# A change to a kernel

A Trainium2 kernel in raw Bass. Each change is traced through the code before it is run; then its result is given, and at the end why.

## The kernel

This version passes the check below. Parts that the changes do not touch are left out, as marked.

~~~python
import math
from contextlib import ExitStack
import concourse.bass as bass
from concourse import mybir
F32 = mybir.dt.float32
BF16 = mybir.dt.bfloat16
I32 = mybir.dt.int32
U32 = mybir.dt.uint32
U16 = mybir.dt.uint16
F32R = mybir.dt.float32r
ALU = mybir.AluOpType
ACT = mybir.ActivationFunctionType
AX = mybir.AxisListType
P = 125
D = 256
KC = D // 128
HEADS = 8
DH = D // HEADS
EPS = 1e-5
FAR = -1.0e30
ds = bass.ds
class Kit:
    def __init__(self, nc, ctx, stage):
        self.nc, self.ctx, self.stage, self.sems, self.unraised = nc, ctx, stage, [], []
        ctx.callback(self.clear)
    def start(self):
        engines = (self.nc.sync, self.nc.scalar, self.nc.vector, self.nc.tensor, self.nc.gpsimd)
        for i, sem in enumerate(self.sems):
            if not any(sem is s for s in self.unraised):
                engines[i % len(engines)].sem_inc(sem, 1)
        self.nc.all_engine_barrier()
        return self.ctx.enter_context(self.nc.Block())
    def clear(self):
        if self.sems:
            self.nc.clear_and_free_semaphores(self.sems)
            self.nc.all_engine_barrier()
    def sb(self, name, shape, dt=F32):
        return self.ctx.enter_context(self.nc.sbuf_tensor(f"{self.stage}_{name}", shape, dt))
    def share(self, *groups):
        sizes = [sum(shape if name is None else 4 * math.prod(shape[1:]) for name, shape in group) for group in groups]
        made = []
        for group, size in zip(groups, sizes):
            whole = [*group, (None, max(sizes) - size)]
            with ExitStack() as part:
                ctx = part if group is not groups[-1] else self.ctx
                took = [ctx.enter_context(self.nc.sbuf_tensor(f"{self.stage}_{name or f'gap{len(made)}_{i}'}", shape if name else [128, shape // 4], F32))
                        for i, (name, shape) in enumerate(whole) if name or shape]
                made.append([t for t, (name, _) in zip(took, [x for x in whole if x[0] or x[1]]) if name])
        return made
    def ps(self, name, shape, dt=F32):
        return self.ctx.enter_context(self.nc.psum_tensor(f"{self.stage}_{name}", shape, dt))
    def sem(self, name):
        self.sems.append(self.nc.alloc_semaphore(f"{self.stage}_{name}"))
        return self.sems[-1]
    def gather_sem(self, name):
        self.unraised.append(self.sem(name))
        return self.sems[-1]
def seen(count):
    return count + 1
class Chain:
    def __init__(self, eng, sem):
        self.eng, self.sem, self.base, self.n = eng, sem, 0, 0
    def at(self, base):
        self.base, self.n = base, 0
    def step(self, ins):
        ins.then_inc(self.sem, 1)
        self.n += 1
    def after(self):
        self.eng.wait_ge(self.sem, seen(self.base + self.n))
    def link(self, ins):
        self.step(ins)
        self.after()
def rsqrt_eps(dve, chain, out, var, tmp):
    v, t = tmp
    chain.link(dve.tensor_scalar(v, var, EPS, None, ALU.add))
    chain.link(dve.tensor_scalar(t.bitcast(I32), v.bitcast(I32), 1, None, ALU.arith_shift_right))
    chain.link(dve.tensor_scalar(out.bitcast(I32), t.bitcast(I32), -1.0, float(0x5F3759DF), ALU.mult, ALU.add))
    for _ in range(3):
        chain.link(dve.tensor_tensor(t, out, out, ALU.mult))
        chain.link(dve.tensor_tensor(t, t, v, ALU.mult))
        chain.link(dve.tensor_scalar(t, t, -0.5, 1.5, ALU.mult, ALU.add))
        if _ < 2:
            chain.link(dve.tensor_tensor(out, out, t, ALU.mult))
    chain.link(dve.tensor_tensor(out, out, t, ALU.mult))
RSQRT_STEPS = 15
AGGREGATE_STEPS = 6
def aggregate_stats(dve, chain, mean, var, stats, size):
    even, odd, dev_even, dev_odd = stats[:, :, 1], stats[:, :, 4], stats[:, :, 2], stats[:, :, 5]
    chain.step(dve.tensor_tensor(mean, even, odd, ALU.add))
    chain.step(dve.tensor_tensor(var, even, odd, ALU.subtract))
    chain.link(dve.tensor_tensor(dev_even, dev_even, dev_odd, ALU.add))
    chain.step(dve.tensor_scalar(mean, mean, 0.5, None, ALU.mult))
    chain.link(dve.scalar_tensor_tensor(out=var, in0=var, scalar=0.25, in1=var, op0=ALU.mult, op1=ALU.mult))
    chain.link(dve.scalar_tensor_tensor(out=var, in0=dev_even, scalar=1.0 / size, in1=var, op0=ALU.mult, op1=ALU.add))
def wait_apart(eng, sem, value, passed):
    eng.wait_ge(sem, value)
    eng.sem_inc(passed, 1)
def split_high(dve, high, whole):
    return dve.tensor_copy(high.bitcast(F32R), whole)
def split_rest(dve, rest, whole, high):
    return dve.tensor_tensor(rest.bitcast(F32R), whole, high, ALU.subtract)
def product_of_parts(pe, out, lhs, rhs, start, stop):
    order = ((0, 0), (0, 1), (1, 0))
    for i, (a, b) in enumerate(order):
        last = pe.matmul(out, lhs[a].bitcast(F32R), rhs[b].bitcast(F32R), start=start and i == 0, stop=stop and i == len(order) - 1)
    return last
HALVES = (slice(0, 112), slice(112, P))
def in_halves(eng, out, in_, sem):
    for part in HALVES:
        eng.dma_start(out[part], in_[part]).then_inc(sem, 16)
# ... lines 111 to 241 stand in the diff
        self.b = k % 2
        count = lambda k: layer * (n_groups // 2 + (k % 2 == 0) * (n_groups % 2)) + (k // 2) + j
        self.m = count(k)
def pipeline(eng, layer, n_groups, steps):
    depth = max(lag for lag, _ in steps)
    def turn(k, j):
        for lag, f in steps:
            g = k - lag
            if isinstance(j, int) and not 0 <= g < n_groups:
                continue
            f(Group(g + 2 * j, j, g, layer, n_groups))
    pairs = (n_groups - depth) // 2
    for k in range(depth):
        turn(k, 0)
    with eng.Fori(0, pairs, 1) as j:
        turn(depth, j)
        turn(depth + 1, j)
    for k in range(depth + 2 * pairs, n_groups + depth):
        turn(k, 0)
def mix(nc, io, dram, keep, NT):
    N = io["x"].shape[0]
    L, _, FF = io["L0_mix_W1"].shape
    NG = NT // 2
    T2 = 2 * P
    FC = FF // 128
    SCALE = float(DH) ** -0.25
    uses = (NG // 2 + NG % 2, NG // 2)
# ... lines 269 to 275 stand in the diff
            [("w1_high", [128, KC, FF]), ("w1_rest", [128, KC, FF]), ("w2_high", [128, FC, D]), ("w2_rest", [128, FC, D]),
             ("uT_high", [128, 2, FC, T2]), (None, at_w1), ("uT_rest", [128, 2, FC, T2]), (None, 4 * (4 * KC * FF // 2 - 2 * FC * T2)),
             ("hT_rest", [128, 2, KC, T2])])
        kT_all = big[:].rearrange("p t d -> p (t d)")[:, 0:KC * N].rearrange("p (k n) -> p k n", k=KC)
        extra = big[0:P]
        wq, wk, wv, wo = (k.sb(n, [128, KC, D]) for n in ("wq", "wk", "wv", "wo"))
# ... lines 282 to 288 stand in the diff
        xhat = k.sb("xhat", [P, 2, 2, D])
        hT = k.sb("hT", [128, 2, KC, T2])
        kexp = k.sb("kexp", [128, 2, KC, T2])
        kt = k.sb("kt", [P, 2, 2, D])
        vt = k.sb("vt", [P, 2, 2, D])
        kmaxs, ksums = k.sb("kmaxs", [128, KC, NG]), k.sb("ksums", [128, KC, NG])
# ... lines 295 to 309 left out
        ps = [k.ps(f"ps{i}", [128, 512]) for i in range(8)]
        def tok(bank):
            return bank[0:P, :].rearrange("p (t d) -> p t d", t=2)
        def feat(bank):
            return bank[:, 0:KC * T2].rearrange("p (k n) -> p k n", k=KC)
# ... lines 315 to 321 stand in the diff
        xhat_ready, xT_in_psum, hT_ready, h_stored = pair("xhat_ready"), pair("xT_in_psum"), pair("hT_ready"), pair("h_stored")
        k_in_psum, kmax_taken, k_copied = pair("k_in_psum"), pair("kmax_taken"), pair("k_copied")
        kbias_ready = k.sem("kbias_ready")
# ... lines 325 to 331 left out
        down_in_psum, down_taken = pair("down_in_psum"), pair("down_taken")
        bias_added = k.sem("bias_added")
        w_high_done, w_split = k.sem("w_high_done"), k.sem("w_split")
# ... lines 335 to 354 stand in the diff
                for i, name in enumerate(("ln1_g", "ln1_b")):
                    sp.dma_start(ln[:, i, :], io[f"L0_mix_{name}"][ds(l, 1)].rearrange("l (k p) -> p (l k)", p=128),
                                 allow_slow_non_contiguous=True).then_inc(wa_loaded, 16)
                sp.dma_start(bo[:], io["L0_mix_bo"][ds(l, 1)][None].broadcast_to([128, 1, D])).then_inc(wa_loaded, 16)
            def load_feed(l):
                for i, name in enumerate(("ln2_g", "ln2_b")):
                    sp.dma_start(ln[:, 2 + i, :], io[f"L0_mix_{name}"][ds(l, 1)].rearrange("l (k p) -> p (l k)", p=128),
                                 allow_slow_non_contiguous=True).then_inc(wb_loaded, 16)
                sp.dma_start(w1[:], io["L0_mix_W1"][ds(l, 1)].rearrange("l (k p) n -> p (l k) n", p=128)).then_inc(wb_loaded, 16)
                sp.dma_start(w2[:], io["L0_mix_W2"][ds(l, 1)].rearrange("l (k p) n -> p (l k) n", p=128)).then_inc(wb_loaded, 16)
                sp.dma_start(b2[:], io["L0_mix_b2"][ds(l, 1)][None].broadcast_to([P, 1, D])).then_inc(wb_loaded, 16)
                sp.dma_start(b1[:], io["L0_mix_b1"][ds(l, 1)].rearrange("l (k p) -> p (l k)", p=128),
                             allow_slow_non_contiguous=True).then_inc(wb_loaded, 16)
            def layer(l):
                wait_apart(sp, res2_done, seen(l * (NG * 2)), passed_sp)
                load_feed(l)
                def store_h(g):
                    wait_apart(sp, hT_ready[g.b], seen(g.m + 1), passed_sp)
                    sp.dma_start(dram["hT"][ds(g.i, 1)].rearrange("g p k n -> p (g k) n"), hT[:, g.b]).then_inc(h_stored[g.b], 16)
# ... lines 374 to 376 left out
                def load_h(g):
                    wait_apart(sp, v_in_psum[g.b], seen(g.m), passed_sp)
                    wait_apart(sp, q_in_psum[g.b], seen(l * uses[g.b]), passed_sp)
                    sp.dma_start(hL[:, g.b], dram["hT"][ds(g.i, 1)].rearrange("g p k n -> p (g k) n")).then_inc(h_loaded[g.b], 16)
                pipeline(sp, l, NG, [(0, load_h)])
                def load_h2(g):
                    wait_apart(sp, q_in_psum[g.b], seen(g.m), passed_sp)
                    wait_apart(sp, v_in_psum[g.b], seen((l + 1) * uses[g.b]), passed_sp)
                    sp.dma_start(hL[:, g.b], dram["hT"][ds(g.i, 1)].rearrange("g p k n -> p (g k) n")).then_inc(h_loaded2[g.b], 16)
# ... lines 386 to 400 left out
            in_halves(sp, dram["mix_out"].rearrange("(t p) d -> p t d", p=P), X, mix_stored)
            sp.wait_ge(mix_stored, seen(32))
        @block.gpsimd
        def _(pool):
# ... lines 405 to 407 left out
            pool.affine_select(out=same_head[:], in_=same_head[:], compare_op=ALU.is_ge, fill=0.0,
                               base=0, pattern=[[-DH, 4], [0, DH]], channel_multiplier=1).then_inc(const_ready, 1)
            pool.wait_ge(const_ready, seen(3))
# ... lines 411 to 417 stand in the diff
                if r:
                    pool.wait_ge(gathered[b], r * (16 * GC))
                    pool.wait_ge(got_stored[b], r * 16)
                    pool.wait_ge(got_a_ready, seen(f - GB + 1))
                for c in range(GC):
                    e = f * GC + c
                    pool.indirect_dma_start(got[:, b, c, :], None, dram["node_rows"],
                                            bass.IndirectOffsetOnAxis(ap=ie[:, e:e + 1], axis=0)).then_inc(gathered[b], 16)
            def store(f):
# ... lines 427 to 430 left out
                pool.dma_start(edge_rows[:, f * GC:(f + 1) * GC, :], got[:, b]).then_inc(got_stored[b], 16)
# ... lines 432 to 451 left out
        def layer_norm_stats(dve, chain, g):
            for t in range(2):
# ... lines 454 to 466 stand in the diff
                chain.at(dve.snap(l * per_layer))
                dve.wait_ge(res2_done, seen(l * (2 * NG)))
                aggregate_stats(dve, chain, mean[:, :, 0], var[:], stats, D)
                rsqrt_eps(dve, chain, rstd[:, :, 0], var[:], (rtmp[:, 0, :], rtmp[:, 1, :]))
                def norm(ready, done):
                    def f(g):
                        dve.wait_ge(done[g.b], seen(g.m))
                        for t in range(2):
                            last = dve.tensor_scalar(xhat[:, g.b, t:t + 1, :], X[:, ds(2 * g.i + t, 1), :], mean[:, ds(2 * g.i + t, 1), 0],
                                                     rstd[:, ds(2 * g.i + t, 1), 0], ALU.subtract, ALU.mult)
                        last.then_inc(ready[g.b], 1)
                    return f
                def key_max(g):
                    dve.wait_ge(k_copied[g.b], seen(g.m + 1))
                    dve.tensor_reduce(kmaxs[:, :, ds(g.i, 1)], kT_all[:, :, ds(g.i * T2, T2)], AX.X, ALU.max).then_inc(kmax_taken[g.b], 1)
# ... lines 482 to 488 left out
                def take_k(g):
                    dve.wait_ge(kx_in_psum[g.b], seen(g.m + 1))
                    dve.wait_ge(ctx_done[g.b], seen(g.m))
                    dve.tensor_copy(kt[:, g.b], tok(ps[g.b])).then_inc(k_ready[g.b], 1)
# ... lines 493 to 508 left out
                dve.tensor_tensor(wm[:], wm[:], bo[:].broadcast_to([128, KC, D]), ALU.add).then_inc(wm_ready, 1)
                def per_head(ap):
                    return ap.rearrange("p t (h e) -> p (t h) e", e=DH)
                def largest(g):
                    dve.wait_ge(q_in_psum[g.b], seen(g.m + 1))
                    dve.tensor_reduce(qmax[:], per_head(tok(ps[g.b])), AX.X, ALU.max).then_inc(q_max_taken[g.b], 1)
                def shift(g):
                    dve.wait_ge(q_max_taken[g.b], seen(g.m + 1))
                    dve.wait_ge(q_exped[g.b], seen(g.m))
                    dve.tensor_tensor(per_head(qs[:, g.b]), per_head(tok(ps[g.b])), qmax[:, :, None].broadcast_to([P, 2 * HEADS, DH]),
                                      ALU.subtract).then_inc(q_shifted[g.b], 1)
                def total(g):
                    dve.wait_ge(q_exped[g.b], seen(g.m + 1))
                    dve.tensor_reduce(qsum[:], per_head(qe[:, g.b]), AX.X, ALU.add).then_inc(q_summed[g.b], 1)
# ... lines 523 to 525 left out
                def normalise(g):
                    dve.wait_ge(q_inverted[g.b], seen(g.m + 1))
                    dve.tensor_tensor(per_head(qe[:, g.b]), per_head(qe[:, g.b]), qrec[:, :, None].broadcast_to([P, 2 * HEADS, DH]),
                                      ALU.mult).then_inc(q_ready[g.b], 1)
                def residual(banks, ready, taken, bias, sem):
                    def f(g):
                        c = Chain(dve, sem)
# ... lines 533 to 535 left out
                        dve.tensor_tensor(rows, tok(ps[banks + g.b]), rows, ALU.add).then_inc(taken[g.b], 1)
                        if bias is None:
                            wait_apart(dve, taken[g.b], seen(g.m + 1), passed_dve)
                        else:
                            dve.wait_ge(taken[g.b], seen(g.m + 1))
                            dve.tensor_tensor(rows, rows, bias[:].broadcast_to([P, 2, D]), ALU.add).then_inc(bias_added, 1)
                            wait_apart(dve, bias_added, seen(l * NG + g.i + 1), passed_dve)
# ... lines 543 to 545 left out
                dve.wait_ge(res1_done, seen((l + 1) * (2 * NG)))
# ... lines 547 to 562 left out
                def split_u(g):
# ... lines 564 to 567 left out
                    def rest(f):
                        dve.wait_ge(u_high_done[f], seen(n + 1))
                        pair_f = slice(2 * f, 2 * f + 2)
# ... lines 571 to 573 left out
                    for f in range(1, FC // 2):
                        high(f)
# ... lines 576 to 582 stand in the diff
        def _(pe):
            ident = keep["ident"]
            pe.wait_ge(const_ready, seen(4))
            with pe.Fori(0, L, 1) as l:
# ... lines 587 to 589 left out
                def to_features(bank, src):
                    for kc in range(KC):
                        for t in range(2):
                            last = pe.transpose(feat(bank)[:, kc, t * P:(t + 1) * P], src[:, t, kc * 128:(kc + 1) * 128], ident[0:P, 0:P])
# ... lines 594 to 600 left out
                for f in range(FC // 2):
                    pe.wait_ge(gelu_done[f], seen(l * NG))
                pe.wait_ge(wa_loaded, seen((l + 1) * (16 * 7)))
                def x_transposes(g):
                    pe.wait_ge(xhat_ready[g.b], seen(g.m + 1))
                    pe.wait_ge(hT_ready[g.b], seen(g.m))
                    to_features(ps[g.b], xhat[:, g.b]).then_inc(xT_in_psum[g.b], 1)
# ... lines 608 to 620 left out
                def kv(g):
# ... lines 622 to 629 left out
                    by_node(ps[2 + g.b], hL[:, g.b], wv).then_inc(v_in_psum[g.b], 1)
# ... lines 631 to 646 left out
                def q_transposes(g):
                    pe.wait_ge(q_ready[g.b], seen(g.m + 1))
                    pe.wait_ge(qT_ready[g.b], seen(g.m))
                    to_features(ps[2 + g.b], qe[:, g.b]).then_inc(qT_in_psum[g.b], 1)
                def queries(g):
                    pe.wait_ge(h_loaded2[g.b], seen((g.m + 1) * 16))
                    pe.wait_ge(q_shifted[g.b], seen(g.m))
                    by_node(ps[g.b], hL[:, g.b], wq).then_inc(q_in_psum[g.b], 1)
                def attend(g):
# ... lines 656 to 658 left out
                    by_node(ps[6 + g.b], qT[:, g.b], wm).then_inc(attn_in_psum[g.b], 1)
# ... lines 660 to 664 left out
                def x1_transposes(g):
                    pe.wait_ge(xhat2_ready[g.b], seen(g.m + 1))
                    pe.wait_ge(h2T_ready[g.b], seen(g.m))
                    to_features(ps[g.b], xhat[:, g.b]).then_inc(x1T_in_psum[g.b], 1)
# ... lines 669 to 693 left out
        def _(act):
            with act.Fori(0, L, 1) as l:
# ... lines 696 to 699 left out
                for f in range(FC // 2):
                    act.wait_ge(up_in_psum[f], seen(l * NG))
                all_of(down_in_psum, l)
                def take_hT(which, in_psum, done, ready):
                    def f(g):
                        act.wait_ge(in_psum[g.b], seen(g.m + 1))
                        done(g)
                        for kc in range(KC):
                            last = act.activation(hT[:, g.b, kc, :], feat(ps[g.b])[:, kc, :], ACT.Identity,
                                                  bias=ln[:, which + 1, kc:kc + 1], scale=ln[:, which, kc:kc + 1])
# ... lines 710 to 714 left out
                def copy_k(g):
                    act.wait_ge(k_in_psum[g.b], seen(g.m + 1))
                    act.activation(kT_all[:, :, ds(g.i * T2, T2)], feat(ps[2 + g.b]), ACT.Copy).then_inc(k_copied[g.b], 1)
# ... lines 718 to 728 left out
                def take_v(g):
                    act.wait_ge(v_in_psum[g.b], seen(g.m + 1))
                    act.wait_ge(ctx_done[g.b], seen(g.m))
                    act.activation(vt[:, g.b], tok(ps[2 + g.b]), ACT.Copy).then_inc(v_ready[g.b], 1)
# ... lines 733 to 735 left out
                def take_qT(g):
                    act.wait_ge(qT_in_psum[g.b], seen(g.m + 1))
                    act.wait_ge(attn_in_psum[g.b], seen(g.m))
                    act.activation(qT[:, g.b], feat(ps[2 + g.b]), ACT.Copy).then_inc(qT_ready[g.b], 1)
                def exp_q(g):
                    act.wait_ge(q_shifted[g.b], seen(g.m + 1))
                    act.wait_ge(qT_in_psum[g.b], seen(g.m))
                    act.activation(qe[:, g.b], qs[:, g.b], ACT.Exp, scale=SCALE).then_inc(q_exped[g.b], 1)
# ... lines 744 to 760 left out
def segments(nc, io, dram, keep, NT, plan_steps):
    N = io["x"].shape[0]
    E = io["src"].shape[0]
# ... lines 764 to 766 left out
    SP_ = 110
    SC = plan_steps // SP_
    with ExitStack() as ctx:
# ... lines 770 to 795 left out
        step = k.sb("step", [SP_, SC])
# ... lines 797 to 865 left out
        def _(dve):
# ... lines 867 to 931 left out
            a_node = keep["a_node"]
# ... lines 933 to 945 left out
def aggregate(nc, io, dram, keep, NT, plan_steps):
    W = D + HEADS
    R = 4
    with ExitStack() as ctx:
# ... lines 950 to 968 left out
        ident_ready, dst_loaded, rows_loaded = k.sem("ident_ready"), ring("dst_loaded"), ring("rows_loaded")
# ... lines 970 to 979 left out
        def in_turns(eng, parts):
# ... lines 981 to 983 left out
            def turns(i, j, n):
# ... lines 985 to 988 left out
                for b in range(n):
                    for (lag, f, field), to in zip(parts, regs):
                        step = i + b - lag
# ... lines 992 to 1023 left out
            dve.tensor_tensor(z_own[:], keep["a_node"][:, :, 0:HEADS], keep["a_node"][:, :, HEADS:], ALU.add).then_inc(z_own_done, 1)
# ... lines 1025 to 1029 left out
            dve.tensor_copy(ident_bf[:], keep["ident"][:]).then_inc(ident_ready, 1)
# ... lines 1031 to 1061 left out
            def transposes(r, b):
                pe.wait_ge(sel_bf_ready[b], seen(r + 1))
                pe.wait_ge(*before(selT_ready, r, b, 2))
                for c in range(4):
                    last = pe.transpose(ps_selT[b % 2][:, c, :], sel_bf[:, b, c, :], ident_bf[:])
                last.then_inc(selT_in_psum[b], 1)
# ... lines 1068 to 1102 left out
def combine_and_route(nc, io, dram, keep, NT, CAP, SLOTS):
    N = io["x"].shape[0]
# ... lines 1105 to 1108 left out
    with ExitStack() as ctx:
# ... lines 1110 to 1112 left out
        base = k.sb("base", [P, NT, D])
        den = k.sb("den", [P, NT, HEADS])
        vecs = k.sb("vecs", [P, 3, D])
        mean, gain, vtmp = k.sb("mean", [P, D]), k.sb("gain", [P, D]), k.sb("vtmp", [P, 2, D])
# ... lines 1117 to 1119 left out
        stats, ln_mean, ln_var, rstd, rtmp = k.sb("stats", [P, NT, 6]), k.sb("ln_mean", [P, NT, 1]), k.sb("ln_var", [P, NT]), k.sb("rstd", [P, NT, 1]), k.sb("rtmp", [P, 2, NT])
# ... lines 1121 to 1129 left out
        ps_t = [k.ps(f"ps_t{b}", [128, 4, 128])[:, 0:KC, 0:P] for b in range(2)]
# ... lines 1131 to 1140 left out
        def _(sp):
# ... lines 1142 to 1150 left out
            done, pieces = 0, 0
# ... lines 1152 to 1268 left out
                        last = pe.transpose(ps_t[b][:, kc, :], h_tile[:, b, kc * 128:(kc + 1) * 128], keep["ident"][0:P, 0:P])
# ... lines 1270 to 1280 left out
        def _(act):
            act.wait_ge(n["centred"], seen(1))
            act.activation(rows[:, :, 0:D], acc[:, :, 0:D], ACT.Square).then_inc(n["squared"], 1)
            with act.Fori(0, NT // 2, 1) as g:
                for b in range(2):
                    act.wait_ge(n["h_ready"], seen(2 * g + b + 1))
                    act.wait_ge(hT_in_psum[b], seen(g))
                    act.activation(h_tile[:, b, None, :], rows[:, ds(2 * g + b, 1), 0:D], ACT.Copy).then_inc(h_copied[b], 1)
                for b in range(2):
                    act.wait_ge(hT_in_psum[b], seen(g + 1))
                    act.wait_ge(gate_done[b], seen(g))
                    act.activation(hT[:, b], ps_t[b], ACT.Copy).then_inc(hT_ready[b], 1)
            act.wait_ge(n["e_in"], seen(1))
            act.activation(e[:], logits[:], ACT.Exp).then_inc(n["e_out"], 1)
def experts(nc, io, dram, keep, TILE, SLOTS):
# ... lines 1296 to 1301 left out
    with ExitStack() as ctx:
# ... lines 1303 to 1307 left out
        tok, tokT = k.sb("tok", [TILE, 2, 2, D]), k.sb("tokT", [128, 2, KC, T2])
# ... lines 1309 to 1312 left out
        ps_t = [k.ps(f"ps_t{b}", [128, 512])[:, 0:KC * T2].rearrange("p (k n) -> p k n", k=KC) for b in range(2)]
# ... lines 1314 to 1316 left out
        w_loaded, tok_loaded, tokT_in_psum, tokT_ready = pair("w_loaded"), pair("tok_loaded"), pair("tokT_in_psum"), pair("tokT_ready")
# ... lines 1318 to 1348 left out
        def _(sp):
            def load(c):
                sp.wait_ge(tokT_in_psum[c.b], seen(c.m))
                sp.dma_start(tok[:, c.b], buf[ds(c.i, 1)].rearrange("c p t d -> p (c t) d")).then_inc(tok_loaded[c.b], 16)
            def store(c):
                sp.wait_ge(y_ready[c.b], seen(c.m + 1))
                sp.dma_start(ybuf[ds(c.i, 1)].rearrange("c p t d -> p (c t) d"), y[:, c.b]).then_inc(y_stored[c.b], 16)
# ... lines 1356 to 1359 left out
        def _(dve):
            def take(c):
                dve.wait_ge(y_in_psum[c.b], seen(c.m + 1))
                dve.wait_ge(y_stored[c.b], seen(c.m * 16))
                dve.tensor_tensor(y[:, c.b], ps_y[c.b], b2[:, c.wb].broadcast_to([TILE, 2, D]), ALU.add).then_inc(y_ready[c.b], 1)
            def split_weights(x, r):
                slot, uses = x % 2, r + x // 2
                dve.wait_ge(w_loaded[slot], seen((uses + 1) * 64))
# ... lines 1368 to 1399 left out
            def transposes(c):
                pe.wait_ge(tok_loaded[c.b], seen((c.m + 1) * 16))
                pe.wait_ge(tokT_ready[c.b], seen(c.m))
                for kc in range(KC):
                    for t in range(2):
                        last = pe.transpose(ps_t[c.b][:, kc, t * TILE:(t + 1) * TILE], tok[:, c.b, t, kc * 128:(kc + 1) * 128], keep["ident"][0:TILE, 0:TILE])
                last.then_inc(tokT_in_psum[c.b], 1)
# ... lines 1407 to 1428 left out
        def _(act):
            def load_weights(x, slot, before):
# ... lines 1431 to 1433 left out
                act.dma_start(w1[:, slot], io["L0_ffn_w1"][one].rearrange("x (k p) n -> p (x k) n", p=128)).then_inc(w_loaded[slot], 16)
                act.dma_start(w2[:, slot], io["L0_ffn_w2"][one].rearrange("x (k p) n -> p (x k) n", p=128)).then_inc(w_loaded[slot], 16)
                act.dma_start(b1[:, slot], io["L0_ffn_b1"][one].rearrange("x (k p) -> p (x k)", p=128),
                              allow_slow_non_contiguous=True).then_inc(w_loaded[slot], 16)
                act.dma_start(b2[:, slot], io["L0_ffn_b2"][one][None].broadcast_to([TILE, 1, D])).then_inc(w_loaded[slot], 16)
# ... lines 1439 to 1442 left out
            def take_T(c):
                act.wait_ge(tokT_in_psum[c.b], seen(c.m + 1))
                act.activation(tokT[:, c.b], ps_t[c.b], ACT.Copy).then_inc(tokT_ready[c.b], 1)
            def relu(c):
                act.wait_ge(w_loaded[c.wb], seen((c.wm + 1) * 64))
# ... lines 1448 to 1455 left out
def collect(nc, io, dram, keep, NT, out):
    LARGEST = 3.4028234663852886e38
    with ExitStack() as ctx:
# ... lines 1459 to 1461 left out
        n = {name: k.sem(name) for name in ("x1_loaded", "stored")}
        gathered = [k.gather_sem(f"gathered{i}") for i in range(NT // 2)]
        done = k.sem("done")
# ... lines 1465 to 1469 left out
        def _(sp):
# ... lines 1471 to 1474 left out
            sp.wait_ge(n["stored"], seen(NT // 2 * 32))
# ... lines 1476 to 1496 left out
def graph_block_kernel(nc, io, out):
    N = io["x"].shape[0]
    NT = N // P
    E = io["src"].shape[0]
    NX = io["L0_ffn_gate_w"].shape[1]
    CAP = max(1, -(-5 * N // (4 * NX)))
    TILE = -(-CAP // 8)
    SLOTS = 8 * TILE
    plan_steps = -(-(E // 512 + NT) // 110) * 110
    def scratch(name, shape, dt=F32):
# ... lines 1507 to 1513 stand in the diff
        "scan": scratch("scan_dram", (E, HEADS)),
        "carry": scratch("carry_dram", (P, HEADS)),
        "rowptr": scratch("rowptr_dram", (N + 1,)),
        "plan": scratch("plan_dram", (2, plan_steps), I32),
        "edge_rows": scratch("edge_rows_dram", (E + 512, D + HEADS)),
        "dst_pad": scratch("dst_pad_dram", (E + 512,), U16),
        "x_plus_xn": scratch("x_plus_xn_dram", (N, D)),
        "x1": scratch("x1_dram", (N, D)),
        "buf": scratch("buf_dram", (NX * SLOTS, D)),
        "ybuf": scratch("ybuf_dram", (NX * SLOTS, D)),
        "hT": scratch("hT_dram", (NT // 2, 128, KC, 2 * P)),
    }
    with ExitStack() as ctx:
        k = Kit(nc, ctx, "keep")
        keep = {
            "ident": k.sb("ident", [128, 128]),
            "a_node": k.sb("a_node", [P, NT, 2 * HEADS]),
            "m_node": k.sb("m_node", [P, NT, HEADS]),
            "pair_parts": k.sb("pair_parts", [P, NT, 3, 2 * HEADS], BF16),
            "plan": k.sb("plan", [4, 2, plan_steps + 8], I32),
# ... lines 1534 to 1541 stand in the diff
            keep["acc"] = held.sb("acc", [P, NT, D + HEADS])
            keep["self"] = held.sb("self", [P, NT, D + HEADS])
# ... lines 1544 to 1562 left out
~~~

## The check

Each version is built for the chip and then run in the instruction-level simulator with its race detector on. The run must end, and the outputs must be finite and agree with the reference within bounds. A version can fail by a data race, a semaphore race, a deadlock, NaN or inf, wrong values, a read of memory that it has not written, or a refusal by the build. The simulator fills memory that was never written with NaN and refuses most reads of bytes that still belong to an earlier tile. The race detector takes semaphore waits and drains, with what follows from them, as order. Queue order serves between TensorE's matmuls and transposes, except in the row-tile case below; on another engine it does not order a compute instruction's write after an earlier compute instruction's read, whatever the distance. It also counts as data races, when nothing orders them, two engines on one PSUM bank and 32-partition quadrant, reads included; two matmuls from different row tiles of one tiling mode into one bank and quadrant; and two Pool instructions in which different Q7 cores both read or both write the same 16 partitions, the cores being counted from each operand's start partition. A wait on an engine's compute instruction covers its earlier compute instructions. Most reads of SBUF or PSUM bytes last written under another tensor's name are refused, padding included.

## Change 1, to the kernel above

~~~diff
--- before.py
+++ after.py
@@ -111,131 +111,179 @@
 def row(vec, parts):
     return vec.rearrange("(a n) -> a n", a=1).broadcast_to([parts, vec.shape[0]])
 def prepare(nc, io, dram, keep, NT):
+    W2 = D + 2 * HEADS
+    CUTS = (0, NT // 5, 3 * NT // 5, NT)
+    PARTS = list(zip(CUTS, CUTS[1:]))
+    SHARE = 2 * NT // 5
+    STORE = NT // 5
+    RT, RH, RX = 3, 4, 3
     with ExitStack() as ctx:
         k = Kit(nc, ctx, "prep")
-        x_all = k.sb("x_all", [P, NT, D])
-        x_twice = k.sb("x_twice", [P, NT, D])
-        stats = k.sb("stats", [P, NT, 6])
-        mean, var = k.sb("mean", [P, NT, 1]), k.sb("var", [P, NT])
-        rstd = k.sb("rstd", [P, NT, 1])
+        X, stats, ie = keep["X"], keep["stats"], keep["ie"]
+        x = k.sb("x", [P, NT, D])
+        raw = k.sb("raw", [P, NT, 6])
+        mean, var = k.sb("mean", [P, NT]), k.sb("var", [P, NT])
+        rstd, shift = k.sb("rstd", [P, NT]), k.sb("shift", [P, NT])
         rtmp = k.sb("rtmp", [P, 2, NT])
-        w = k.sb("w", [128, KC, D + 2 * HEADS])
+        w = k.sb("w", [128, KC, W2])
         att = k.sb("att", [128, 2, D])
         w_att = k.sb("w_att", [128, KC, 2, D])
-        xn_tile = k.sb("xn_tile", [P, 2, D])
-        xnT = k.sb("xnT", [128, 2, KC, P])
-        table = k.sb("table", [P, NT, D + 2 * HEADS])
-        ps_t = [k.ps(f"ps_t{b}", [128, KC, P]) for b in range(2)]
-        ps_h = [k.ps(f"ps_h{b}", [P, 512]) for b in range(2)]
-        x_loaded, w_loaded = k.sem("x_loaded"), k.sem("w_loaded")
-        ident_zero, ident_ready = k.sem("ident_zero"), k.sem("ident_ready")
-        dve_done = k.sem("dve_done")
-        w_ready = k.sem("w_ready")
-        xn_ready = k.sem("xn_ready")
-        xn_copied = [k.sem(f"xn_copied{b}") for b in range(2)]
-        xnT_in_psum = [k.sem(f"xnT_in_psum{b}") for b in range(2)]
-        xnT_ready = [k.sem(f"xnT_ready{b}") for b in range(2)]
-        xh_in_psum = [k.sem(f"xh_in_psum{b}") for b in range(2)]
-        xh_ready = [k.sem(f"xh_ready{b}") for b in range(2)]
-        ad_kept, x_copied, sum_ready = k.sem("ad_kept"), k.sem("x_copied"), k.sem("sum_ready")
-        stored, edges_copied, pad_ready = k.sem("stored"), k.sem("edges_copied"), k.sem("pad_ready")
+        xnT = k.sb("xnT", [128, RX, KC, P])
+        table = k.sb("table", [P, NT, W2])
+        ps_t = [k.ps(f"ps_t{b}", [128, 4, 128])[:, 0:KC, 0:P] for b in range(RT)]
+        ps_h = [k.ps(f"ps_h{b}", [P, 512]) for b in range(RH)]
         pad = k.sb("pad", [1, 512], U16)
         E = io["src"].shape[0]
         dst, dst_short = k.sb("dst", [P, E // P], I32), k.sb("dst_short", [P, E // P], U16)
-        dst_loaded, dst_ready = k.sem("dst_loaded"), k.sem("dst_ready")
+        x_loaded = [k.sem(f"x_loaded{g}") for g in range(len(PARTS))]
+        w_loaded, w_ready = k.sem("w_loaded"), k.sem("w_ready")
+        ident_zero, ident_ready, pad_ready = k.sem("ident_zero"), k.sem("ident_ready"), k.sem("pad_ready")
+        dve_done, shift_ready = k.sem("dve_done"), k.sem("shift_ready")
+        xn_ready, xnT_in_psum, xnT_ready, xh_in_psum = (k.sem(n) for n in ("xn_ready", "xnT_in_psum", "xnT_ready", "xh_in_psum"))
+        rows_by_act, rows_by_dve = k.sem("rows_by_act"), k.sem("rows_by_dve")
+        sum_ready, xn_counted, ad_kept = k.sem("sum_ready"), k.sem("xn_counted"), k.sem("ad_kept")
+        sums_stored, edges_copied, pad_stored = (k.sem(n) for n in ("sums_stored", "edges_copied", "pad_stored"))
+        nodes_stored = [k.sem(f"nodes_stored{i}") for i in range(5)]
+        dst_loaded, dst_ready, src_loaded = k.sem("dst_loaded"), k.sem("dst_ready"), k.sem("src_loaded")
         block = k.start()
+        def by_act(t):
+            return t < SHARE
+        def wait_rows(eng, t):
+            if by_act(t):
+                eng.wait_ge(rows_by_act, seen(t + 1))
+            else:
+                eng.wait_ge(rows_by_dve, seen(t - SHARE + 1))
         @block.sync
         def _(sp):
+            x_v = io["x"].rearrange("(t p) d -> p t d", p=P)
+            sums_v = dram["x_plus_xn"].rearrange("(t p) d -> p t d", p=P)
+            nodes_v = dram["node_rows"].rearrange("(t p) d -> p t d", p=P)
+            for g, (a, b) in enumerate(PARTS):
+                in_halves(sp, x[:, a:b, :], x_v[:, a:b, :], x_loaded[g])
             in_halves(sp, dst, io["dst"].rearrange("(p c) -> p c", p=P), dst_loaded)
-            sp.dma_start(w[:, :, 0:D], io["L0_gnn_W"].rearrange("(k p) d -> p k d", p=128)).then_inc(w_loaded, 16)
-            for i, name in enumerate(("L0_gnn_att_src", "L0_gnn_att_dst")):
-                sp.dma_start(att[:, i, :], row(io[name].rearrange("h d -> (h d)"), 128)).then_inc(w_loaded, 16)
-            in_halves(sp, x_all, io["x"].rearrange("(t p) d -> p t d", p=P), x_loaded)
+            in_halves(sp, ie, dram["src"], src_loaded)
+            def store_sums(g):
+                a, b = PARTS[g]
+                sp.wait_ge(sum_ready, seen(g + 1))
+                in_halves(sp, sums_v[:, a:b, :], x[:, a:b, :], sums_stored)
+            def store_nodes(i):
+                a, b = i * STORE, (i + 1) * STORE
+                wait_rows(sp, b - 1)
+                in_halves(sp, nodes_v[:, a:b, :], table[:, a:b, 0:D + HEADS], nodes_stored[i])
+            store_sums(0)
+            store_nodes(0)
+            store_sums(1)
+            store_nodes(1)
             sp.wait_ge(dst_ready, seen(1))
             in_halves(sp, dram["dst_pad"][0:E].rearrange("(p c) -> p c", p=P), dst_short, edges_copied)
             sp.wait_ge(pad_ready, seen(1))
             sp.dma_start(dram["dst_pad"][E:E + 512].rearrange("(a c) -> a c", a=1), pad[:]).then_inc(edges_copied, 16)
-            sp.wait_ge(xn_ready, seen(NT))
-            in_halves(sp, dram["res"][0].rearrange("(t p) d -> p t d", p=P), x_all, stored)
-            for b in range(2):
-                sp.wait_ge(xh_ready[b], seen(NT // 2))
-            sp.wait_ge(sum_ready, seen(1))
-            in_halves(sp, dram["node_rows"].rearrange("(t p) d -> p t d", p=P), table[:, :, 0:D + HEADS], stored)
-            in_halves(sp, dram["x_plus_xn"].rearrange("(t p) d -> p t d", p=P), x_twice, stored)
-            sp.wait_ge(stored, seen(96))
-            sp.dma_start(dram["edge_rows"][E:E + 512, :], dram["node_rows"][0:512, :]).then_inc(stored, 16)
-            sp.wait_ge(stored, seen(112))
+            store_sums(2)
+            store_nodes(2)
+            sp.wait_ge(nodes_stored[0], seen(32))
+            sp.dma_start(dram["edge_rows"][E:E + 512, :], dram["node_rows"][0:512, :]).then_inc(pad_stored, 16)
+            store_nodes(3)
+            store_nodes(4)
+            sp.wait_ge(pad_stored, seen(16))
             sp.wait_ge(edges_copied, seen(48))
+            sp.wait_ge(src_loaded, seen(32))
+            sp.wait_ge(sums_stored, seen(32 * len(PARTS)))
+            for i in range(1, 5):
+                sp.wait_ge(nodes_stored[i], seen(32))
         @block.gpsimd
         def _(pool):
-            pool.memset(pad[:], 1 << 14).then_inc(pad_ready, 1)
             pool.memset(keep["ident"][:], 0.0).then_inc(ident_zero, 1)
             pool.wait_ge(ident_zero, seen(1))
             pool.affine_select(out=keep["ident"][:], in_=keep["ident"][:], compare_op=ALU.not_equal, fill=1.0,
                                base=0, pattern=[[-1, 128]], channel_multiplier=1).then_inc(ident_ready, 1)
+            pool.memset(pad[:], 1 << 14).then_inc(pad_ready, 1)
+            for g, (a, b) in enumerate(PARTS):
+                pool.wait_ge(xn_ready, seen(b))
+                pool.tensor_tensor(x[:, a:b, :], x[:, a:b, :], X[:, a:b, :], ALU.add).then_inc(sum_ready, 1)
         @block.vector
         def _(dve):
             chain = Chain(dve, dve_done)
+            dve.wait_ge(w_loaded, seen(48))
+            chain.step(dve.tensor_tensor(w_att[:, :, 0, :], w[:, :, 0:D], att[:, 0:1, :].broadcast_to([128, KC, D]), ALU.mult))
+            chain.link(dve.tensor_tensor(w_att[:, :, 1, :], w[:, :, 0:D], att[:, 1:2, :].broadcast_to([128, KC, D]), ALU.mult))
+            for kc in range(KC):
+                dve.tensor_reduce(w[:, kc, D:W2], w_att[:, kc].rearrange("p a (h e) -> p (a h) e", e=DH), AX.X, ALU.add).then_inc(w_ready, 1)
+            for g, (a, b) in enumerate(PARTS):
+                part = slice(a, b)
+                dve.wait_ge(x_loaded[g], seen(32))
+                for t in range(a, b):
+                    chain.step(dve.bn_stats(raw[:, t, :], x[:, t, :]))
+                chain.after()
+                aggregate_stats(dve, chain, mean[:, part], var[:, part], raw[:, part, :], D)
+                rsqrt_eps(dve, chain, rstd[:, part], var[:, part], (rtmp[:, 0, part], rtmp[:, 1, part]))
+                dve.scalar_tensor_tensor(out=shift[:, part], in0=mean[:, part], scalar=-1.0, in1=rstd[:, part],
+                                         op0=ALU.mult, op1=ALU.mult).then_inc(shift_ready, 1)
             dve.wait_ge(dst_loaded, seen(32))
             dve.tensor_copy(dst_short[:], dst[:]).then_inc(dst_ready, 1)
-            dve.wait_ge(w_loaded, seen(48))
-            chain.link(dve.tensor_tensor(w_att[:, :, 0, :], w[:, :, 0:D], att[:, 0:1, :].broadcast_to([128, KC, D]), ALU.mult))
-            chain.link(dve.tensor_tensor(w_att[:, :, 1, :], w[:, :, 0:D], att[:, 1:2, :].broadcast_to([128, KC, D]), ALU.mult))
-            for kc in range(KC):
-                dve.tensor_reduce(w[:, kc, D:D + 2 * HEADS], w_att[:, kc].rearrange("p a (h e) -> p (a h) e", e=DH),
-                                  AX.X, ALU.add).then_inc(w_ready, 1)
-            dve.wait_ge(x_loaded, seen(32))
-            dve.tensor_copy(x_twice[:], x_all[:]).then_inc(x_copied, 1)
-            base = chain.n
-            with dve.Fori(0, NT, 1) as t:
-                dve.bn_stats(stats[:, ds(t, 1), :], x_all[:, ds(t, 1), :]).then_inc(dve_done, 1)
-            dve.wait_ge(dve_done, seen(base + NT))
-            chain.at(base + NT)
-            aggregate_stats(dve, chain, mean[:, :, 0], var[:], stats, D)
-            rsqrt_eps(dve, chain, rstd[:, :, 0], var[:], (rtmp[:, 0, :], rtmp[:, 1, :]))
-            with dve.Fori(0, NT, 1) as t:
-                dve.tensor_scalar(x_all[:, ds(t, 1), :], x_all[:, ds(t, 1), :], mean[:, ds(t, 1), 0], rstd[:, ds(t, 1), 0],
-                                  ALU.subtract, ALU.mult).then_inc(xn_ready, 1)
-            dve.wait_ge(x_copied, seen(1))
-            dve.wait_ge(xn_ready, seen(NT))
-            dve.tensor_tensor(x_twice[:], x_twice[:], x_all[:], ALU.add).then_inc(sum_ready, 1)
-            with dve.Fori(0, NT // 2, 1) as g:
-                for b in range(2):
-                    dve.wait_ge(xh_in_psum[b], seen(g + 1))
-                    dve.tensor_copy(table[:, ds(2 * g + b, 1), :], ps_h[b][:, None, 0:D + 2 * HEADS]).then_inc(xh_ready[b], 1)
-            for b in range(2):
-                dve.wait_ge(xh_ready[b], seen(NT // 2))
-            dve.tensor_copy(keep["a_node"][:], table[:, :, D:D + 2 * HEADS]).then_inc(ad_kept, 1)
+            def count_xn(t):
+                dve.wait_ge(xn_ready, seen(t + 1))
+                dve.bn_stats(stats[:, t, :], X[:, t, :]).then_inc(xn_counted, 1)
+            done = 0
+            for t in range(SHARE, NT):
+                while done * (NT - SHARE) < (t - SHARE + 1) * NT and done < t + 1:
+                    count_xn(done)
+                    done += 1
+                dve.wait_ge(xh_in_psum, seen(t + 1))
+                dve.tensor_copy(table[:, t, :], ps_h[t % RH][:, 0:W2]).then_inc(rows_by_dve, 1)
+            for t in range(done, NT):
+                count_xn(t)
+            wait_rows(dve, SHARE - 1)
+            wait_rows(dve, NT - 1)
+            dve.tensor_copy(keep["a_node"][:], table[:, :, D:W2]).then_inc(ad_kept, 1)
         @block.tensor
         def _(pe):
             pe.wait_ge(ident_ready, seen(1))
-            pe.wait_ge(w_ready, seen(KC))
-            with pe.Fori(0, NT // 2, 1) as g:
-                for b in range(2):
-                    pe.wait_ge(xn_copied[b], seen(g + 1))
-                    pe.wait_ge(xnT_ready[b], seen(g))
-                    for kc in range(KC):
-                        last = pe.transpose(ps_t[b][:, kc, :], xn_tile[:, b, kc * 128:(kc + 1) * 128],
-                                            keep["ident"][0:P, 0:P])
-                    last.then_inc(xnT_in_psum[b], 1)
-                for b in range(2):
-                    pe.wait_ge(xnT_ready[b], seen(g + 1))
-                    pe.wait_ge(xh_ready[b], seen(g))
-                    for kc in range(KC):
-                        last = pe.matmul(ps_h[b][:, 0:D + 2 * HEADS], xnT[:, b, kc, :], w[:, kc, :],
-                                         start=(kc == 0), stop=(kc == KC - 1))
-                    last.then_inc(xh_in_psum[b], 1)
+            def transposes(t):
+                pe.wait_ge(xn_ready, seen(t + 1))
+                if t >= RT:
+                    pe.wait_ge(xnT_ready, seen(t - RT + 1))
+                for kc in range(KC):
+                    last = pe.transpose(ps_t[t % RT][:, kc, :], X[:, t, kc * 128:(kc + 1) * 128], keep["ident"][0:P, 0:P])
+                last.then_inc(xnT_in_psum, 1)
+            def project(t):
+                pe.wait_ge(xnT_ready, seen(t + 1))
+                if t == 0:
+                    pe.wait_ge(w_ready, seen(KC))
+                if t >= RH:
+                    wait_rows(pe, t - RH)
+                for kc in range(KC):
+                    last = pe.matmul(ps_h[t % RH][:, 0:W2], xnT[:, t % RX, kc, :], w[:, kc, :], start=(kc == 0), stop=(kc == KC - 1))
+                last.then_inc(xh_in_psum, 1)
+            for s in range(NT + 2):
+                if s < NT:
+                    transposes(s)
+                if s >= 2:
+                    project(s - 2)
         @block.scalar
         def _(act):
-            with act.Fori(0, NT // 2, 1) as g:
-                for b in range(2):
-                    act.wait_ge(xn_ready, seen(2 * g + b + 1))
-                    act.wait_ge(xnT_in_psum[b], seen(g))
-                    act.activation(xn_tile[:, b, :], x_all[:, ds(2 * g + b, 1), :], ACT.Copy).then_inc(xn_copied[b], 1)
-                for b in range(2):
-                    act.wait_ge(xnT_in_psum[b], seen(g + 1))
-                    act.wait_ge(xh_in_psum[b], seen(g))
-                    act.activation(xnT[:, b], ps_t[b][:], ACT.Copy).then_inc(xnT_ready[b], 1)
+            act.dma_start(w[:, :, 0:D], io["L0_gnn_W"].rearrange("(k p) d -> p k d", p=128)).then_inc(w_loaded, 16)
+            for i, name in enumerate(("L0_gnn_att_src", "L0_gnn_att_dst")):
+                act.dma_start(att[:, i, :], row(io[name].rearrange("h d -> (h d)"), 128)).then_inc(w_loaded, 16)
+            def normalise(t):
+                g = next(i for i, (a, b) in enumerate(PARTS) if a <= t < b)
+                if t == PARTS[g][0]:
+                    act.wait_ge(shift_ready, seen(g + 1))
+                act.activation(X[:, t, :], x[:, t, :], ACT.Identity, bias=shift[:, t:t + 1], scale=rstd[:, t:t + 1]).then_inc(xn_ready, 1)
+            def take_T(t):
+                act.wait_ge(xnT_in_psum, seen(t + 1))
+                if t >= RX:
+                    act.wait_ge(xh_in_psum, seen(t - RX + 1))
+                act.activation(xnT[:, t % RX], ps_t[t % RT], ACT.Copy).then_inc(xnT_ready, 1)
+            def take_rows(t):
+                act.wait_ge(xh_in_psum, seen(t + 1))
+                act.activation(table[:, t, :], ps_h[t % RH][:, 0:W2], ACT.Copy).then_inc(rows_by_act, 1)
+            for s in range(NT + 4):
+                if s < NT:
+                    normalise(s)
+                if 1 <= s <= NT:
+                    take_T(s - 1)
+                if s >= 4 and by_act(s - 4):
+                    take_rows(s - 4)
 class Group:
     def __init__(self, i, j, k, layer, n_groups):
         self.i = i
@@ -269,7 +317,7 @@
     E_LOCAL = dram["src"].shape[1]
     with ExitStack() as ctx:
         k = Kit(nc, ctx, "mix")
-        X = k.sb("X", [P, NT, D])
+        X, stats, ie = keep["X"], keep["stats"], keep["ie"]
         at_w1 = 4 * (NT * D - 4 * KC * FF - 2 * FC * T2)
         (big, w1, w2, hL), (w1_high, w1_rest, w2_high, w2_rest, uT_high, uT_rest, hT_rest) = k.share(
             [("big", [128, NT, D]), ("w1", [128, KC, FF]), ("w2", [128, FC, D]), ("hL", [128, 2, KC, T2])],
@@ -282,7 +330,6 @@
         ln = k.sb("ln", [128, 4, KC])
         bo, b2 = k.sb("bo", [128, 1, D]), k.sb("b2", [P, 1, D])
         b1 = k.sb("b1", [128, FC])
-        stats = k.sb("stats", [P, NT, 6])
         mean, var = k.sb("mean", [P, NT, 1]), k.sb("var", [P, NT])
         rstd = k.sb("rstd", [P, NT, 1])
         rtmp = k.sb("rtmp", [P, 2, NT])
@@ -315,7 +362,7 @@
         pair = lambda name: [k.sem(f"{name}{b}") for b in range(2)]
         x_loaded = k.sem("x_loaded")
         wa_loaded, wb_loaded = k.sem("wa_loaded"), k.sem("wb_loaded")
-        dve_done, stats0_done = k.sem("dve_done"), k.sem("stats0_done")
+        dve_done = k.sem("dve_done")
         res1_done, res2_done = k.sem("res1_done"), k.sem("res2_done")
         q_max_taken, q_summed, q_inverted = pair("q_max_taken"), pair("q_summed"), pair("q_inverted")
         const_ready = k.sem("const_ready")
@@ -335,20 +382,16 @@
         h_high_done, h_split = pair("h_high_done"), pair("h_split")
         u_high_done, u_split = ([k.sem(f"{n}{f}") for f in range(FC // 2)] for n in ("u_high_done", "u_split"))
         mix_stored = k.sem("mix_stored")
-        ie = k.sb("src_idx", [P, E_LOCAL], U32)
         GC = 8
         GB = 3
         got = k.sb("got", [P, GB, GC, D + HEADS])
         got_a = k.sb("got_a", [P, 2, GB, GC, HEADS])
         got_a_ready = k.sem("got_a_ready")
-        src_loaded = k.sem("src_loaded")
         gathered, got_stored = ([k.gather_sem(f"{n}{b}") for b in range(GB)] for n in ("gathered", "got_stored"))
         got_a_stored = k.gather_sem("got_a_stored")
         block = k.start()
         @block.sync
         def _(sp):
-            in_halves(sp, ie, dram["src"], src_loaded)
-            in_halves(sp, X, dram["res"][0].rearrange("(t p) d -> p t d", p=P), x_loaded)
             def load_first(l):
                 for tile, name in ((wk, "Wk"), (wv, "Wv"), (wq, "Wq"), (wo, "Wo")):
                     sp.dma_start(tile[:], io[f"L0_mix_{name}"][ds(l, 1)].rearrange("l (k p) n -> p (l k) n", p=128)).then_inc(wa_loaded, 16)
@@ -411,7 +454,6 @@
             pool.affine_select(out=same_head[:], in_=same_head[:], compare_op=ALU.is_ge, fill=0.0,
                                base=DH - 1, pattern=[[DH, 4], [0, DH]], channel_multiplier=-1).then_inc(const_ready, 1)
             edge_rows = dram["edge_rows"][0:P * E_LOCAL, :].rearrange("(p c) w -> p c w", p=P)
-            pool.wait_ge(src_loaded, seen(32))
             fills = E_LOCAL // GC
             def gather(f):
                 r, b = f // GB, f % GB
@@ -454,13 +496,6 @@
                 chain.step(dve.bn_stats(stats[:, ds(2 * g.i + t, 1), :], X[:, ds(2 * g.i + t, 1), :]))
         @block.vector
         def _(dve):
-            dve.wait_ge(x_loaded, seen(32))
-            stats0 = Chain(dve, stats0_done)
-            def first_stats(g):
-                stats0.at(g.i * 2)
-                layer_norm_stats(dve, stats0, g)
-            pipeline(dve, 0, NG, [(0, first_stats)])
-            dve.wait_ge(stats0_done, seen(2 * NG))
             chain = Chain(dve, dve_done)
             per_layer = 2 * (AGGREGATE_STEPS + RSQRT_STEPS) + 6
             with dve.Fori(0, L, 1) as l:
@@ -576,7 +611,7 @@
                         rest(f - 1)
                     rest(FC // 2 - 1)
                 pipeline(dve, l, NG, [(0, norm(xhat2_ready, x1T_in_psum)), (1, split_h), (4, residual(6, down_in_psum, down_taken, b2, res2_done)), (2, split_u)])
-            dve.wait_ge(x_loaded, seen(64))
+            dve.wait_ge(x_loaded, seen(32))
             dve.wait_ge(res2_done, seen(L * NG * 2))
             dve.tensor_tensor(X[:], X[:], extra, ALU.add).then_inc(out_ready, 1)
         @block.tensor
@@ -1507,7 +1542,6 @@
         return nc.dram_tensor(name, shape, dt, kind="Internal").ap()
     dram = {
         "src": io["src"].bitcast(U32).rearrange("(p c) -> p c", p=P),
-        "res": scratch("res_dram", (1, N, D)),
         "mix_out": scratch("mix_dram", (N, D)),
         "node_rows": scratch("node_rows_dram", (N, D + HEADS)),
         "a_edge": scratch("a_edge_dram", (P, E // P * HEADS)),
@@ -1534,8 +1568,13 @@
             "slot": k.sb("slot", [P, NT], U32),
             "weight": k.sb("weight", [P, NT]),
         }
-        prepare(nc, io, dram, keep, NT)
-        mix(nc, io, dram, keep, NT)
+        with ExitStack() as span:
+            tokens = Kit(nc, span, "tok")
+            keep["X"] = tokens.sb("X", [P, NT, D])
+            keep["stats"] = tokens.sb("stats", [P, NT, 6])
+            keep["ie"] = tokens.sb("ie", [P, E // P], U32)
+            prepare(nc, io, dram, keep, NT)
+            mix(nc, io, dram, keep, NT)
         segments(nc, io, dram, keep, NT, plan_steps)
         with ExitStack() as span:
             held = Kit(nc, span, "graph")
~~~

### Trace

Step 1. Hunks in order.
- `prepare` is rewritten. `x` holds the input, `keep["X"]` the normalised rows and `raw` the input statistics. `keep["stats"]` takes the statistics of X and `keep["ie"]` the source indices. Three `ps_t` and four `ps_h` banks replace two and two, and `xnT` has three slots. The loops over t are unrolled, and PARTS, SHARE and STORE come from NT/5.
- `mix`: X, stats and ie come from `keep`. Its own `X`, `stats`, `src_idx`, `stats0_done` and `src_loaded` go, along with the two loads, Pool's wait and the first-statistics pipeline. The last `x_loaded` wait drops from 64 to 32.
- `graph_block_kernel`: `res` goes. A `tok` Kit holds X, stats and ie around `prepare` and `mix`.

Step 2. NT. N is not printed. Five stores of `STORE = NT // 5` tiles cover the table only if 5 divides NT. The passing `share` needs `at_w1 = 4 * (NT * D - 4 * KC * FF - 2 * FC * T2)` not below zero. With FF = 512 that is 256 NT >= 4096 + 2000, so NT is at least 24. The odd-group terms in `uses` do not settle NT. If NT were 32, tiles 30 and 31 would never reach `node_rows`, and Pool's gathers would read unwritten rows. No printed line states 32, while the fifths and the literal `range(5)` suggest a multiple of five. This stays a risk. Below, NT = 40 serves as the example: CUTS 0, 8, 24, 40; SHARE 16; STORE 8.

Step 3. Statistics on DVE. For g = 0, `x_loaded[0]` reaches 32 from two halves, then eight `bn_stats` go through `chain.step` and `chain.after()`. Does every dependent read wait? In `aggregate_stats` the third instruction links, which covers the first two. `rsqrt_eps` ends on a link, so the `shift` instruction reads settled `mean` and `rstd`. The slices per part are disjoint, and only chain instructions raise `dve_done`, so counts and waits agree. Before this, `w_att` is written by a step and a link and then reduced into `w[:, kc, D:W2]`; PE waits for `w_ready` 2.

Step 4. ACT. `normalise(0)` waits for `shift_ready` 1, and again at t = 8 and t = 24. `bias=shift[:, t:t+1], scale=rstd[:, t:t+1]` are [P,1] pointers, and the result x·rstd − mean·rstd equals the old subtract and multiply. The DVE completion behind `shift_ready` also covers the earlier `rstd` write.

Step 5. Pool overwrites `x[:, a:b, :]` in place. Could ACT or DVE still be reading? Pool waits for `xn_ready` b, ACT's completion for tile b−1, which covers its earlier reads. ACT had waited for DVE's `shift` instruction, issued after the `bn_stats` wait, so DVE's reads are behind it too. Both operands are SBUF tensors starting at partition 0. SP's `store_sums` waits for `sum_ready`, and nothing writes x later.

Step 6. PSUM rings. `transposes(0..2)` fill banks 0 to 2. `transposes(3)` waits for `xnT_ready` 1, which is `take_T(0)`'s read of bank 0; t = 20 waits for 18 and t = 39 for 37, each the copy of tile t−3. `take_T(3)` rewrites `xnT` slot 0 after `xh_in_psum` 1, which is `project(0)`. `project(4)` waits for row 0 and `project(19)` for ACT's row 15. `project(20)` turns to `rows_by_dve` 1, row 16, in the same bank 0; `project(39)` needs row 35, DVE count 20. Each bank has one user at a time. Seven banks of 2 KiB fit the eight, and 272 fp32 fit one bank.

Step 7. Can these waits form a cycle? ACT's step s takes T of s−1, needing `transposes(s-1)` and `project(s-4)`. PE reaches `project(s-4)` in its step s−2, needing `take_T(s-4)` from ACT's step s−3, and the row of s−8, taken by ACT at its step s−4 or by DVE.
DVE at t = 16 first counts `done` = 0 and 1, since 0·24 < 40 and 1·24 < 40 but 2·24 is not. At t = 39 the limit is `done` < 40, so a count needs at most `normalise(t)`, already behind `xh_in_psum` t+1. DVE never waits for something PE can make only after DVE's own later row. `take_rows(15)` occurs at s = 19, before `project(20)` needs DVE at all. At the end NT + 4 steps finish every `take_T`. No cycle appears.

Step 8. SP's stores. `store_nodes(0)` waits for ACT row 7 and `store_nodes(1)` for row 15. `store_nodes(2)` waits for DVE count 8, rows 16 to 23. SHARE being two stores, no store mixes the two engines. The padding copy reads `node_rows[0:512]` after `nodes_stored[0]` 32. That store covers 125·STORE rows, and STORE >= 5 gives 625, enough. DMA semaphores are waited only at full totals: 96 sums, 48 edges, 32 src, and 32 for each node store. The Trainium skill's DMA page says only a full count means landed; these are full counts.

Step 9. Removed waits in `mix`. Who fills X, stats and ie first? ACT writes all X tiles. `count_xn` writes all 40 stats, each after `xn_ready`. SP waits for `src_loaded` 32. All precede the end of `prepare`, whose Kit clears and then calls `all_engine_barrier()`, and `mix` begins with another in `k.start()`. The lines inside Block are not shown; the passing `a_node` copy, never waited on `ad_kept`, relies on the same stage boundary. That is a small remainder, not a finding.
The tensors keep their names, so no other name's bytes are read. Layer 0 reads `stats` where the old pipeline put the same numbers. `x_loaded` loses exactly the 32 of the X load; the load of `extra` stands in left-out lines.

Step 10. Space and legality. In `prepare`, x, X and table replace `x_all`, `x_twice` and table; the growth is mostly ie, 4·E/P bytes. `mix` merely moves its tensors outward. PE transposes X [125 x 128] into [128 x 125] fp32, and `a_node` is copied after `wait_rows` for 15 and 39. No printed use of `res` remains.

Step 11. Weighing. No fault follows from the printed lines. The riskiest new access is Pool's in-place sum over x, closed by `pool.wait_ge(xn_ready, seen(b))` together with ACT's `shift_ready` wait. The open risk is an NT not divisible by five, which would leave `node_rows` partly unwritten. The forecast is a pass.

Verdict before the run: it passes the check (chance of passing: 80 in 100).

### Result

The version passed the check. It also gave the right result on a Trainium2 chip.

## Why change 1 passed

A near version failed with a semaphore race:

~~~text
SemaphoreRace: SP (I-123) waits for semaphore $120 prep_nodes_stored >= 33, which can be met by SP (I-103) (incremented it to 17), SP (I-104) (incremented it to 33) and also by SP (I-120) (incremented it to 81), SP (I-121) (incremented it to 97): on hardware the wait may pass after either.
~~~

From that version to this one:

~~~diff
--- before.py
+++ after.py
@@ -143,5 +143,6 @@
         rows_by_act, rows_by_dve = k.sem("rows_by_act"), k.sem("rows_by_dve")
         sum_ready, xn_counted, ad_kept = k.sem("sum_ready"), k.sem("xn_counted"), k.sem("ad_kept")
-        sums_stored, nodes_stored, edges_copied, pad_stored = (k.sem(n) for n in ("sums_stored", "nodes_stored", "edges_copied", "pad_stored"))
+        sums_stored, edges_copied, pad_stored = (k.sem(n) for n in ("sums_stored", "edges_copied", "pad_stored"))
+        nodes_stored = [k.sem(f"nodes_stored{i}") for i in range(5)]
         dst_loaded, dst_ready, src_loaded = k.sem("dst_loaded"), k.sem("dst_ready"), k.sem("src_loaded")
         block = k.start()
@@ -169,5 +170,5 @@
                 a, b = i * STORE, (i + 1) * STORE
                 wait_rows(sp, b - 1)
-                in_halves(sp, nodes_v[:, a:b, :], table[:, a:b, 0:D + HEADS], nodes_stored)
+                in_halves(sp, nodes_v[:, a:b, :], table[:, a:b, 0:D + HEADS], nodes_stored[i])
             store_sums(0)
             store_nodes(0)
@@ -180,5 +181,5 @@
             store_sums(2)
             store_nodes(2)
-            sp.wait_ge(nodes_stored, seen(32 * -(-512 // (STORE * P))))
+            sp.wait_ge(nodes_stored[0], seen(32))
             sp.dma_start(dram["edge_rows"][E:E + 512, :], dram["node_rows"][0:512, :]).then_inc(pad_stored, 16)
             store_nodes(3)
@@ -188,5 +189,6 @@
             sp.wait_ge(src_loaded, seen(32))
             sp.wait_ge(sums_stored, seen(32 * len(PARTS)))
-            sp.wait_ge(nodes_stored, seen(32 * 5))
+            for i in range(1, 5):
+                sp.wait_ge(nodes_stored[i], seen(32))
         @block.gpsimd
         def _(pool):
~~~

The spot that could most easily break is the copy `dram["edge_rows"][E:E + 512, :]` from `dram["node_rows"][0:512, :]`. It is issued after `store_nodes(0)`, `store_nodes(1)` and `store_nodes(2)`, and needs only store 0. `sp.wait_ge(nodes_stored[0], seen(32))` holds because `nodes_stored[i]` receives only store i's two 16-increments, so 33 (the raised 1 plus 32) means both halves landed.

The near version put all five stores on one semaphore. Its message has the wait for 33 met by I-103 (17) and I-104 (33), but also by I-120 (81) and I-121 (97). Counting from 1 at 32 per store, 81 and 97 are likely store 2's halves. Nothing orders them after store 0 or after the wait, so their increments could fill the count while node rows 0 to 511 are still landing. The copy could then take stale rows. The split list removes this, and `for i in range(1, 5)` covers the other stores at the end.

The deciding rule is on the DMA skill page: two DMAs in flight sharing a semaphore can pass a wait early, so use one per in-flight slot. The message reports the same. No chip run of the near version is shown; this version was right on a chip.

The trace in hindsight. Step 8 decided it: it checked the per-store totals of 32 and the padding copy's wait on `nodes_stored[0]`. It did not spell out that a shared count could be filled by a later store. Recounted: 96 sums, 48 edges, and STORE >= 5 giving 625 rows; the near message's 33 also needs STORE * P >= 512. Step 2 guessed FF = 512 and NT = 40; its doubt about unwritten `node_rows` is settled by the pass and the chip result, though NT itself stays unprinted. Step 9 leaned on left-out Block lines; the simulator found no race there.

To carry over. When one of several DMA stores in flight must be waited for separately, check that every increment of its semaphore that the wait does not count is ordered after the wait or after the counted increments, since a shared count can otherwise be filled by a later store.
